# A change to a kernel

A Trainium2 kernel in raw Bass. Each change is traced through the code before it is run; then its result is given, and at the end why.

## The inputs

The reference program's inputs, by name, type and shape:

~~~text
L0_attn_x: float32 [16, 256, 128]
L0_attn_W_qkv: float32 [128, 384]
L0_attn_b_qkv: float32 [384]
L0_attn_W_out: float32 [128, 128]
L0_attn_b_out: float32 [128]
L0_ffn_ln1_g: float32 [128]
L0_ffn_ln1_b: float32 [128]
L0_ffn_attn_w: float32 [128, 128]
L0_ffn_ln2_g: float32 [128]
L0_ffn_ln2_b: float32 [128]
L0_ffn_gate_w: float32 [8, 128]
L0_ffn_gate_proj: float32 [8, 512, 128]
L0_ffn_up_proj: float32 [8, 512, 128]
L0_ffn_down_proj: float32 [8, 128, 512]
~~~

## The kernel

This version passes the check below. Parts that the changes do not touch are left out, as marked.

~~~python
import concourse.bass as bass
import concourse.mybir as mybir
from contextlib import ExitStack
import numpy as np
F32 = mybir.dt.float32
F32R = mybir.dt.float32r
BF16 = mybir.dt.bfloat16
I32 = mybir.dt.int32
U32 = mybir.dt.uint32
ALU = mybir.AluOpType
ACT = mybir.ActivationFunctionType
AX = mybir.AxisListType
B, S, D = 16, 256, 128
P = 128
NT = S // P
T = B * S
E, TOPK, INTER = 8, 2, 512
NC = INTER // P
EPS = 1e-5
# ... lines 20 to 45 stand in the diff
BQ, BK, BV, G1, B1, G2, B2 = range(256, 263)
NPAR_A = 263
WVT, WO, BOUT, AW, GW = 263, 391, 519, 647, 775
NPAR = 783
C_ID, C_TRI, C_ONE, C_IOTA8, C_BASE, C_SLOT, C_CUM = 0, 128, 256, 384, 392, 400, 424
NCON = C_CUM + E * E
def constants():
    c = np.zeros((P, NCON), np.float32)
    c[:, C_ID:C_ID + P] = np.eye(P)
    c[:, C_TRI:C_TRI + P] = np.triu(np.ones((P, P)), 1)
# ... lines 56 to 62 stand in the diff
    p = np.arange(P)[:, None, None]
    b, t = np.divmod(np.arange(TOKEN_TILES)[None, :, None], NT)
    d = ((b * P + p) * NT + t) * TOPK + np.arange(TOPK)[None, None, :]
    fill = Y_ROWS + np.arange(P)[:, None]
    return np.concatenate([d.reshape(P, -1), fill], axis=1).astype(np.int32)
NDST = TOKEN_TILES * TOPK + 1
RING = 4
# ... lines 70 to 75 stand in the diff
    w_v = weights.rearrange("p (j n) -> p j n", j=3)
    out_v = out.rearrange("b (p t) d -> b p (t d)", p=P)
    expert_rows = nc.dram_tensor("expert_rows", [X_ROWS, ROW], F32, kind="Internal").ap()
    moe_rows = nc.dram_tensor("moe_rows", [Y_ROWS, D], F32, kind="Internal").ap()
    moe_v = moe_rows.rearrange("(b p t k) d -> b p (t k d)", p=P, k=TOPK, t=NT)
    with ExitStack() as ctx:
        def sb(name, shape, dt=F32):
            return ctx.enter_context(nc.sbuf_tensor(name, shape, dt))
        def ring(name, shape, dt=F32, n=2):
            return [sb(f"{name}{i}", shape, dt) for i in range(n)]
        def sem(name):
            return ctx.enter_context(nc.semaphore(name))
        params = sb("params", [P, NPAR])
        const = sb("const", [P, NCON])
        dests = sb("dests", [P, NDST], I32)
# ... lines 91 to 94 left out
        bv_wide = sb("bv_wide", [P, P])
        b1_wide = sb("b1_wide", [P, P])
        b2_wide = sb("b2_wide", [P, P])
        minus_mean = sb("minus_mean", [P, P])
# ... lines 99 to 111 left out
        rows = sb("rows", [P, TOKEN_TILES, TOPK, ROW])
# ... lines 113 to 140 left out
        base = sb("base", [P, E])
# ... lines 142 to 147 left out
        cnt_i = sb("cnt_i", [1, E], I32)
        full_i = sb("full_i", [1, E], I32)
        cumm = sb("cumm", [1, E, E])
        cfull = sb("cfull", [1, E])
        cum = sb("cum", [1, E])
        named = sb("named", [1, E + 1])
        cnamed = sb("cnamed", [1, E])
        taken = sb("taken", [1, E + 1])
        step_e = sb("step_e", [1, E])
        done = sb("done", [1, LAST_SLOTS, E])
        donet = sb("donet", [1, LAST_SLOTS, E])
# ... lines 159 to 186 stand in the diff
        var3 = ring("var3", [P, GT])
        rs3 = ring("rs3", [P, GT])
        shift3 = ring("shift3", [P, GT])
        xs_flat = xs[:, :, :, :].rearrange("p b t d -> p (b t d)")
        xs_tile = lambda g: xs[:, g // NT, g % NT, :]
        banks = [ctx.enter_context(nc.psum_tensor(f"bank{i}", [P, 512], F32)) for i in range(8)]
        side = lambda b: 1 if b % 2 and b < 2 * FILL else 0
        in_qp, in_s, in_vo = [banks[1], banks[0]], [banks[3], banks[2]], [banks[5], banks[4]]
        in_nr = banks[7]
# ... lines 196 to 202 left out
        in_r = lambda g: (in_nr if g >= FILL - 2 else banks[6])[:, NT * A_COLS:]
# ... lines 204 to 206 left out
        in_a = lambda b: in_nr if b % 2 else banks[6] if b // 2 < FILL - 2 else banks[4] if b // 2 == FILL - 2 else banks[5]
        ps_a = lambda b: in_a(b)[:, 0:NT * A_COLS].rearrange("p (t c) -> p t c", t=NT)
        def tiles(g):
            return slice(GT * g, GT * g + GT)
        FREE = LAST_FROM
# ... lines 212 to 220 stand in the diff
                 "bsplit_zero bias_ready bq_ready wide_ready g1aw_done c_ps wa_done waT_ps waT_sb gate_ps wa_ready b2g_done "
                 "vo_ones dest_ready half_ready "
                 "k_ps q_sb v_ps v_sb s_ps max_done prob_done pT_ps pT_sb "
                 "o_ps rinv_done y_done st0_done mv0_done v0_done r0_done "
                 "sd0_done ratio_done lift_done shift0_done x1_done n1T_ps n1T_sb "
                 "a_ps h_done st2_done mv2_done v2_done r2_done c_shift_done "
                 "za_done zb_done zc_done lg_done "
# ... lines 228 to 240 stand in the diff
            return per * (i // n + 1)
        def at(q, r, first=0):
            g, left = divmod(q - r - CHUNKS // 2, CHUNKS)
            return g if left == 0 and first <= g < GROUPS else None
        def second(q, r):
            g = at(q, r)
            return g if g is not None and g >= FILL else None
# ... lines 248 to 254 stand in the diff
                lo, hi = X_LOADS[i]
                sp.dma_start(xs[:, lo:hi, :, :], x[:, lo:hi, :, :]).then_inc(x_in[i], 16)
            def load_xt(g):
                if g >= NXT:
                    sp.wait_ge(sm["v_ps"], 2 * (g - NXT) + 2)
                sp.dma_start(xT[g % NXT][:, :, :], xt[:, 2 * g:2 * g + 2, :]).then_inc(xt_in[g % NXT], 16)
            sp.dma_start(params[:, 0:NPAR_A], par[:, 0:NPAR_A]).then_inc(sm["para_in"], 16)
            def load_piece(i):
                if i >= NWR:
                    sp.wait_ge(sm["wlo_done" if i % 2 else "wlo2_done"], (i - NWR) // 2 + 1)
                sp.dma_start(w_raw[i % NWR], w_v[:, 0:2, i * WP:(i + 1) * WP]).then_inc(w_in[i % NWR], 16)
            load_xt(0)
            sp.dma_start(params[:, NPAR_A:NPAR], par[:, NPAR_A:NPAR]).then_inc(sm["par_in"], 16)
            sp.dma_start(const[:, :], con).then_inc(sm["con_in"], 16)
# ... lines 269 to 272 left out
            sp.dma_start(dests[:, :], dst).then_inc(sm["dst_in"], 16)
# ... lines 274 to 281 left out
            for i in range(12, B):
# ... lines 283 to 285 left out
            sp.wait_ge(sm["wlo_done"], B // 2)
            sp.wait_ge(sm["wlo2_done"], B // 2)
            for i in range(4):
# ... lines 289 to 298 stand in the diff
                if q == STEADY + 4:
                    load_x(4)
                for e in range(E):
# ... lines 302 to 324 stand in the diff
                if b >= YR:
                    sp.wait_ge(sm["z_done"], b - YR + 1)
                sp.dma_start(yin[b][:, :, :, :].rearrange("p t k d -> p (t k d)"), moe_v[b]
                             ).then_inc(y_in[b % YR], 16)
            for b in range(B):
                sp.wait_ge(sm["o_done"], NT * b + NT)
                sp.dma_start(out_v[b], xs[:, b, :, :].rearrange("p t d -> p (t d)")).then_inc(o_sent, 16)
            sp.wait_ge(o_sent, 16 * B)
        @block.tensor
        def _(pe):
            mm = nc.tensor.matmul
# ... lines 336 to 339 left out
            def qk(b):
                pe.wait_ge(xt_in[b // 2 % NXT], turn(b // 2, NXT))
                if b >= 2:
                    pe.wait_ge(sm["pT_sb"], b - 1 if b < 2 * FILL else b)
# ... lines 344 to 346 left out
                mm(ps_k(b), params[:, WK:WK + D], xt_of(b), start=True, stop=True).then_inc(sm["k_ps"], 1)
            def values(b):
# ... lines 349 to 353 left out
                if b >= 2:
                    pe.wait_ge(sm["y_done"], NT * (b - 1 if b < 2 * FILL else b))
                if b > 2 * FILL:
                    pe.wait_ge(sm["zb_done"], b - 2 if b % 2 else b - 3)
                mm(ps_v(b), ones[:, :], bias_split[:, :, :], start=True, stop=False)
                for t in range(NT):
                    last = mm(ps_v(b)[:, t, :], xt_of(b)[:, tok(t)], wvo[:, :], start=False, stop=(t == NT - 1))
                last.then_inc(sm["v_ps"], 1)
            def scores(b):
                pe.wait_ge(sm["q_sb"], 2 * b + 2)
                if b >= 2:
                    pe.wait_ge(sm["prob_done"], NT * (b - 1 if b < 2 * FILL else b))
                for t in range(NT):
                    last = mm(ps_s(b)[:, t * S:(t + 1) * S], qT[b % 2][:, tok(t)], kT[b % 2][:, :], start=True, stop=True)
                last.then_inc(sm["s_ps"], 1)
            def turn_prob(b):
                pe.wait_ge(sm["prob_done"], NT * b + NT)
                for kt in range(NT):
                    for t in range(NT):
                        last = nc.tensor.transpose(ps_p(b)[:, kt * S + t * P:kt * S + (t + 1) * P],
                                                   prob[b % 2][:, t, kt * P:(kt + 1) * P], ident)
                last.then_inc(sm["pT_ps"], 1)
            def context(b):
                pe.wait_ge(sm["pT_sb"], b + 1)
                pe.wait_ge(sm["v_sb"], b + 1)
                for t in range(NT):
                    for kt in range(NT):
                        last = mm(ps_o(b)[:, t, :], probT[b % 2][:, kt, tok(t)],
                                  vo[b % 2][:, kt, 0:D + 1], start=(kt == 0), stop=(kt == NT - 1))
                last.then_inc(sm["o_ps"], 1)
            def turn_n1(g):
                if g == 0:
                    pe.wait_ge(sm["wa_ready"], 1)
                elif g <= FILL - 2:
                    pe.wait_ge(sm["zb_done"], 2 * g)
                else:
                    pe.wait_ge(sm["base_done"], g)
                for j in range(GT):
                    pe.wait_ge(sm["x1_done"], GT * g + j + 1)
                    last = nc.tensor.transpose(ps_n[:, tok(j)], xs_tile(GT * g + j), ident)
                last.then_inc(sm["n1T_ps"], 1)
            def attn_w(b):
# ... lines 396 to 399 left out
                if b % 2 == 0 and g >= FILL - 2:
                    pe.wait_ge(sm["y_done"], NT * min(2 * max(g, FILL - 1) + (3 if g >= FILL - 1 else 2), B))
                for t in range(NT):
                    last = mm(ps_a(b)[:, t, :], nT[:, tok(b % 2 * NT + t)], wa[:, :], start=True, stop=True)
                last.then_inc(sm["a_ps"], 1)
            def rank(g):
# ... lines 406 to 408 left out
                pe.wait_ge(sm["zb_done"], 2 * g + 2)
                mm(ps_rt(g), tri[:, :], m[:, :, :], start=True, stop=False)
                for u in range(GT):
# ... lines 412 to 475 stand in the diff
                    pe.wait_ge(sm["tn_done"], i + 1)
                    if i == 0:
                        pe.wait_ge(sm["base_done"], FILL - 2)
                    else:
                        pe.wait_ge(sm["t32_done"], i)
                    nc.tensor.transpose(ps_x, tn[i % 2][:, :], ident).then_inc(sm["xr_ps"], 1)
# ... lines 482 to 629 left out
        def _(act):
            A = nc.scalar.activation
# ... lines 632 to 636 left out
            def query_key(b):
# ... lines 638 to 640 left out
                A(qT[b % 2][:, :], ps_q(b), ACT.Identity, bias=bq_s[:, :], scale=QSCALE).then_inc(sm["q_sb"], 1)
                A(kT[b % 2][:, :], ps_k(b), ACT.Identity, bias=col(BK)).then_inc(sm["q_sb"], 1)
            def values(b):
# ... lines 644 to 648 left out
                A(vo[b % 2][:, :, 0:D], ps_v(b), ACT.Copy).then_inc(sm["v_sb"], 1)
# ... lines 650 to 656 left out
            def prob_turned(b):
# ... lines 658 to 660 left out
                A(flat(probT[b % 2][:, :, :]), ps_p(b), ACT.Copy).then_inc(sm["pT_sb"], 1)
# ... lines 662 to 667 left out
            def n1_turned(g):
# ... lines 669 to 671 left out
                A(nT[:, :], ps_n, ACT.Copy).then_inc(sm["n1T_sb"], 1)
            def second_copy(g):
                act.wait_ge(sm["h_done"], tiles(g).stop)
                A(rows[:, tiles(g), 1, 0:D], rows[:, tiles(g), 0, 0:D], ACT.Copy).then_inc(sm["dup_done"], 1)
            def gap_exp(g):
                act.wait_ge(sm["gap_done"], g + 1)
                if g >= 2:
                    act.wait_ge(sm["wts_done"], 2 * (g - 1))
# ... lines 680 to 699 stand in the diff
                        act.wait_ge(sm["ga_done"], i - 1)
                    A(th[i % 2][:, :], ps_g(i)[:, :], ACT.Tanh, scale=0.5).then_inc(sm["th_done"], 1)
                i = tile(q, 0)
                if i is not None:
                    act.wait_ge(xr_in[i % RING], turn(i))
                    if i >= 2:
# ... lines 706 to 717 stand in the diff
                    gap_exp(g)
                g = at(q, 12, FILL - 1)
# ... lines 720 to 722 left out
                g = at(q, 13, FILL - 1)
                if g is not None:
                    n1_turned(g)
            def late(q):
                g = at(q, 0, FILL + 1)
# ... lines 728 to 750 left out
                if g is not None:
                    prob_turned(2 * g + 1)
# ... lines 753 to 759 stand in the diff
            query_key(1)
            cast(0)
# ... lines 762 to 764 left out
            A(wa_T[:, :], banks[6][:, 0:D], ACT.Copy).then_inc(sm["waT_sb"], 1)
# ... lines 766 to 850 left out
            for g in range(GROUPS):
                act.wait_ge(sm["shift3_done"], g + 1)
                act.wait_ge(sm["rs3_done"], g + 1)
                for j in range(GT):
                    b, t = 2 * g + j // NT, j % NT
                    A(xs[:, b, t, :], ps_z(b)[:, t, :], ACT.Identity,
                      bias=shift3[g % 2][:, j:j + 1], scale=rs3[g % 2][:, j:j + 1]).then_inc(sm["o_done"], 1)
        @block.vector
        def _(dve):
            V = nc.vector
            dve.wait_ge(sm["para_in"], 16)
            V.tensor_copy(bv_wide[:, :], params[:, BV:BV + 1].to_broadcast([P, P])).then_inc(sm["wide_ready"], 1)
            V.tensor_scalar(b1_wide[:, :], params[:, B1:B1 + 1].to_broadcast([P, P]), 1.0 / D, None, ALU.mult
                            ).then_inc(sm["wide_ready"], 1)
            V.tensor_copy(b2_wide[:, :], params[:, B2:B2 + 1].to_broadcast([P, P])).then_inc(sm["wide_ready"], 1)
            V.memset(minus_mean[:, :], -1.0 / D).then_inc(sm["wide_ready"], 1)
# ... lines 867 to 883 left out
            V.tensor_tensor(rest[0][:, :], bias[:, :], part_hi[:, :], ALU.subtract).then_inc(sm["bias_done"], 1)
# ... lines 885 to 892 left out
            V.tensor_tensor(rest[1][:, :], rest[0][:, :], part_mid[:, :], ALU.subtract).then_inc(sm["bias_done"], 1)
# ... lines 894 to 897 left out
            V.tensor_tensor(wa[:, 0:D], g1_aw[:, :], banks[4][:, 0:D], ALU.add).then_inc(sm["wa_done"], 1)
            V.tensor_tensor(wa[:, D:D + E], g2_gw[:, :], banks[4][:, D:D + E], ALU.add).then_inc(sm["wa_done"], 1)
            V.tensor_copy(b2_gate[:, :], banks[4][:, D + E:D + 2 * E]).then_inc(sm["b2g_done"], 1)
# ... lines 901 to 903 left out
            V.tensor_copy(base[:, :], const[:, C_BASE:C_BASE + E]).then_inc(sm["base_init"], 1)
            V.memset(named[:, :], 0.0).then_inc(sm["named_init"], 1)
            V.memset(cnamed[:, :], 0.0).then_inc(sm["named_init"], 1)
# ... lines 907 to 914 stand in the diff
                if b >= 2:
                    dve.wait_ge(sm["prob_done"], NT * (b - 1))
                V.tensor_reduce(negmax[b % 2][:, :], ps_s(b).rearrange("p (t k) -> p t k", t=NT), AX.X, ALU.max,
                                negate=True).then_inc(sm["max_done"], 1)
            def residual(b):
# ... lines 920 to 924 left out
                for t in range(NT):
                    V.scalar_tensor_tensor(xs[:, b, t, :], ps_o(b)[:, t, 0:D], rinv[b % 2][:, t:t + 1],
                                           xs[:, b, t, :], ALU.mult, ALU.add).then_inc(sm["y_done"], 1)
                for t in range(NT):
                    dve.wait_ge(sm["y_done"], NT * b + t + 1)
# ... lines 930 to 940 left out
            def x1_scale(g):
# ... lines 942 to 944 left out
                V.tensor_tensor(lift[:, :], sd0[:, 1, :], mv0[g % 2][:, :, 0], ALU.subtract).then_inc(sm["lift_done"], 1)
# ... lines 946 to 993 left out
            def choose(g):
# ... lines 995 to 999 left out
                V.tensor_tensor(gap[g % 2][:, :], top[:, :, 1], top[:, :, 0], ALU.subtract).then_inc(sm["gap_done"], 1)
# ... lines 1001 to 1010 left out
            def places(g):
# ... lines 1012 to 1021 left out
                V.tensor_tensor(base[:, :], ps_t(g), base[:, :], ALU.add).then_inc(sm["base_done"], 1)
                dve.wait_ge(sm["exp2_done"], g + 1)
                V.reciprocal(rows[:, tiles(g), 0, C_W], exp2[:, :]).then_inc(sm["wts_done"], 1)
# ... lines 1025 to 1027 left out
                                    ).then_inc(sm["place_done"], 1)
                dve.wait_ge(sm["wts_done"], 2 * g + 1)
                V.tensor_tensor(rows[:, tiles(g), 1, C_W], rows[:, tiles(g), 0, C_W], ex[g % 2][:, :], ALU.mult
# ... lines 1031 to 1046 stand in the diff
                                const[0:1, C_CUM:C_CUM + E * E].rearrange("p (a b) -> p a b", a=E), ALU.mult
                                ).then_inc(sm["plan_step"], 1)
                V.tensor_tensor(step_e[:, :], named[:, 1:E + 1], full_i[:, :], ALU.subtract).then_inc(sm["plan_step"], 1)
                dve.wait_ge(sm["plan_step"], at + 3)
                V.tensor_reduce(cfull[:, :], cumm[:, :, :], AX.X, ALU.add).then_inc(sm["plan_step"], 1)
                dve.wait_ge(sm["plan_step"], at + 5)
                V.tensor_tensor(cum[:, :], cfull[:, :], cnamed[:, :], ALU.subtract).then_inc(sm["plan_step"], 1)
                dve.wait_ge(sm["plan_step"], at + 6)
                V.tensor_tensor(done[:, 0:n, :], cum[:, :].unsqueeze(1).to_broadcast([1, n, E]),
                                const[0:1, C_SLOT:C_SLOT + n].unsqueeze(2).to_broadcast([1, n, E]),
                                ALU.is_le).then_inc(sm["plan_step"], 1)
                dve.wait_ge(sm["plan_step"], at + 7)
                V.scalar_tensor_tensor(donet[:, 0:n, :], step_e[:, :].unsqueeze(1).to_broadcast([1, n, E]), float(REGION),
                                       done[:, 0:n, :], ALU.add, ALU.mult).then_inc(sm["plan_step"], 1)
                V.tensor_reduce(eidx[:, 0:n], done[:, 0:n, :], AX.X, ALU.add).then_inc(sm["plan_step"], 1)
                dve.wait_ge(sm["plan_step"], at + 8)
                V.tensor_reduce(past[:, 0:n], donet[:, 0:n, :], AX.X, ALU.add).then_inc(sm["plan_step"], 1)
                dve.wait_ge(sm["plan_step"], at + 9)
                V.tensor_scalar(woff[:, first:first + n], eidx[:, 0:n], float(E - 1), float(INTER), ALU.min, ALU.mult
                                ).then_inc(sm["plan_done"], 1)
                dve.wait_ge(sm["plan_step"], at + 10)
                V.scalar_tensor_tensor(ereg[:, 0:n], past[:, 0:n], named[0:1, 0:1], const[0:1, C_SLOT:C_SLOT + n],
                                       ALU.add, ALU.add).then_inc(sm["plan_step"], 1)
                dve.wait_ge(sm["plan_step"], at + 11)
                V.tensor_scalar(rowoff[:, first:first + n], ereg[:, 0:n], float(PAD_ROW), None, ALU.min
# ... lines 1072 to 1100 stand in the diff
                    dve.wait_ge(sm["u_ps"], i + 1)
                    V.tensor_tensor(hid[i % 2][:, :], hid[i % 2][:, :], ps_u(i)[:, :], ALU.mult
                                    ).then_inc(sm["hid_done"], 1)
            def early(q):
# ... lines 1105 to 1108 left out
                g = at(q, 2, FILL + 1)
# ... lines 1110 to 1127 left out
            def late(q):
# ... lines 1129 to 1132 left out
                if g is not None:
                    choose(g)
                g = at(q, 19)
# ... lines 1136 to 1142 stand in the diff
            dve.wait_ge(sm["dst_in"], 16)
# ... lines 1144 to 1152 stand in the diff
            split(0)
            split(2)
            split(4)
# ... lines 1156 to 1187 left out
            variances(2)
            choose(1)
# ... lines 1190 to 1196 stand in the diff
            residual(8)
            hidden(4)
# ... lines 1199 to 1202 left out
            largest(10)
            variances(4)
            logits(2)
# ... lines 1206 to 1212 stand in the diff
                    early(q)
                    experts(q)
                late(q)
# ... lines 1216 to 1221 left out
            for b in range(B):
# ... lines 1223 to 1240 left out
            last_shift(GROUPS - 1)
        @block.gpsimd
        def _(pool):
            G = nc.gpsimd
            pool.wait_ge(sm["half_ready"], 1)
            last_row = pool.to_reg(Y_ROWS - 1)
            def send(g, i, k):
                G.indirect_dma_start(
                    out=expert_rows[:, :],
# ... lines 1250 to 1256 stand in the diff
                        out=moe_rows[:, :],
                        out_offset=bass.IndirectOffsetOnAxis(ap=xrow[i % XR][:, C_DST:C_DST + 1].bitcast(I32), axis=0),
                        in_=ysb[i % RING][:, :], in_offset=None, bounds_check=last_row, oob_is_err=False
                    ).then_inc(y_sent[i % RING], 16)
                i = tile(q, 0)
                if i is not None and i < 2 * TOKEN_TILES:
                    pool.wait_ge(sm["h_done"], i // 2 + 1)
                    pool.wait_ge(sm["n1T_ps"], i // (2 * GT) + 1)
                    at_cols = slice(i % 2 * RES, i % 2 * RES + RES)
                    G.tensor_tensor(xs_tile(i // 2)[:, at_cols], xs_tile(i // 2)[:, at_cols], rows[:, i // 2, 0, at_cols],
# ... lines 1267 to 1289 left out
            def second_root(g):
# ... lines 1291 to 1295 left out
                G.tensor_tensor(r2[g % 2][:, :], v2[g % 2][:, :], mhalf[:, 0:GT], ALU.pow
                                ).then_inc(sm["r2_done"], 1)
            def late(q):
# ... lines 1299 to 1302 left out
                g = at(q, 15)
                if g is not None:
# ... lines 1305 to 1312 stand in the diff
            split(5)
            split(7)
# ... lines 1315 to 1333 left out
            for g in range(GROUPS):
# ... lines 1335 to 1339 left out
                if g < GROUPS // 2:
                    b = 8 + 2 * g
                    pool.wait_ge(y_in[b % YR], turn(b, YR))
# ... lines 1343 to 1370 left out
~~~

## The check

Each version is built for the chip and then run in the instruction-level simulator with its race detector on. The run must end, and the outputs must be finite and agree with the reference within bounds. A version can fail by a data race, a semaphore race, a deadlock, NaN or inf, wrong values, a read of memory that it has not written, or a refusal by the build. The simulator fills memory that was never written with NaN and refuses most reads of bytes that still belong to an earlier tile. The race detector takes semaphore waits and drains, with what follows from them, as order. Queue order serves between TensorE's matmuls and transposes, except in the row-tile case below; on another engine it does not order a compute instruction's write after an earlier compute instruction's read, whatever the distance. It also counts as data races, when nothing orders them, two engines on one PSUM bank and 32-partition quadrant, reads included; two matmuls from different row tiles of one tiling mode into one bank and quadrant; and two Pool instructions in which different Q7 cores both read or both write the same 16 partitions, the cores being counted from each operand's start partition. A wait on an engine's compute instruction covers its earlier compute instructions. Most reads of SBUF or PSUM bytes last written under another tensor's name are refused, padding included.

## Change 1, to the kernel above

~~~diff
--- before.py
+++ after.py
@@ -20,26 +20,30 @@
 QSCALE = float(D) ** -0.5
 C_SHIFT, C_R, C_W, C_DST = D, D + 1, D + 2, D + 3
 ROW = D + 4
-REGION = T + P
+ROWS2 = 2 * P
+REGION = T + ROWS2
 PAD_ROW = E * REGION
-X_ROWS = PAD_ROW + P
+X_ROWS = PAD_ROW + ROWS2
 Y_ROWS = T * TOPK
-MOE_TILES = T * TOPK // P + E - 1
+PAIRS = T * TOPK // ROWS2 + E - 1
+MOE_TILES = 2 * PAIRS
 TOKEN_TILES = T // P
 RES = D // 2
 A_COLS = D + 2 * E
 GROUPS = B // 2
 GT = 2 * NT
 CHUNKS = 8
-SLOTS = 8
+SLOTS = 4
 LAST = GROUPS - 1
-LAST_FROM = SLOTS * (LAST - 1)
-LAST_SLOTS = MOE_TILES - LAST_FROM
+PLAN_FROM = 2
+LAST_PAIR = SLOTS * (LAST - PLAN_FROM)
+LAST_FROM = 2 * LAST_PAIR
+LAST_SLOTS = PAIRS - LAST_PAIR
 FILL = 5
 STEADY = CHUNKS * FILL
-TILE_FROM = STEADY
+TILE_FROM = STEADY + CHUNKS
 def plan_of(i):
-    return min(i // SLOTS + 1, LAST)
+    return min(i // (2 * SLOTS) + PLAN_FROM, LAST)
 X_LOADS = [(0, 2), (2, 4), (4, 8), (8, 12), (12, 16)]
 X_LOAD_OF = {b: i for i, (lo, hi) in enumerate(X_LOADS) for b in range(lo, hi)}
 WQ, WK = 0, 128
@@ -56,7 +60,7 @@
     c[:, C_ONE:C_ONE + P] = 1.0
     c[:, C_IOTA8:C_IOTA8 + E] = np.arange(E)
     c[:, C_BASE:C_BASE + E] = np.arange(E) * REGION
-    c[:, C_SLOT:C_SLOT + LAST_SLOTS] = np.arange(LAST_SLOTS) * P
+    c[:, C_SLOT:C_SLOT + LAST_SLOTS] = np.arange(LAST_SLOTS) * ROWS2
     c[:, C_CUM:C_CUM + E * E] = np.tril(np.ones((E, E))).reshape(-1)
     return c
 def destinations():
@@ -70,6 +74,7 @@
 YR = 8
 NWR = 12
 NWD = 8
+NWN = 4
 NXT = 3
 XR = 12
 def block_kernel(nc, x, xt, par, con, dst, weights, out):
@@ -159,28 +164,26 @@
         eidx = sb("eidx", [1, LAST_SLOTS])
         past = sb("past", [1, LAST_SLOTS])
         ereg = sb("ereg", [1, LAST_SLOTS])
-        woff = sb("woff", [1, MOE_TILES], I32)
-        rowoff = sb("rowoff", [1, MOE_TILES], I32)
+        woff = sb("woff", [1, PAIRS], I32)
+        rowoff = sb("rowoff", [1, PAIRS], I32)
         fill_at = sb("fill_at", [1, E], I32)
-        fill = sb("fill", [P, ROW])
+        fill = sb("fill", [P, 2, ROW])
         NW = E * INTER
         WP = NW // B
-        w_hi = sb("w_hi", [P, 2, NW], F32R)
-        w_lo = sb("w_lo", [P, 2, NW], F32R)
+        w_split = sb("w_split", [P, B, 2, 2, WP], F32R)
+        w_flat = w_split[:, :, :, :, :].rearrange("p i l j n -> p (i l j n)").bitcast(F32).rearrange("p (n f) -> p n f", f=4)
+        w_now = ring("w_now", [P, 2, 2, WP], F32R, n=NWN)
         wd = sb("wd", [P, NW])
-        w_raw = [wd[:, k * 2 * WP:(k + 1) * 2 * WP].rearrange("p (j n) -> p j n", j=2) for k in range(NWD)] + [
-            a[:, :, :] for a in ring("w_raw", [P, 2, WP], n=NWR - NWD)]
-        xrow = ring("xrow", [P, ROW], n=XR)
-        tn = ring("tn", [P, D])
-        t32 = ring("t32", [P, P])
-        t_hi = ring("t_hi", [P, P], F32R)
-        t_lo = ring("t_lo", [P, P], F32R)
         th = ring("th", [P, INTER])
         hid = ring("hid", [P, INTER])
-        hidT = ring("hidT", [P, INTER])
+        w_raw = [wd[:, k * 2 * WP:(k + 1) * 2 * WP].rearrange("p (j n) -> p j n", j=2) for k in range(NWD)] + [
+            a[:, :].rearrange("p (j n) -> p j n", j=2) for a in th + hid]
+        xrow = ring("xrow", [P, ROW], n=XR)
+        tn, t32 = [b2_wide, minus_mean], [bv_wide, b1_wide]
+        t_hi = ring("t_hi", [P, ROWS2], F32R)
+        t_lo = ring("t_lo", [P, ROWS2], F32R)
         ysb = ring("ysb", [P, D], n=RING)
-        YB = NT * TOPK * D
-        yin = [w_lo[:, b * YB // NW, b * YB % NW:b * YB % NW + YB].bitcast(F32).rearrange(
+        yin = [w_split[:, b, 1, :, :].rearrange("p j n -> p (j n)").bitcast(F32).rearrange(
             "p (t k d) -> p t k d", t=NT, k=TOPK) for b in range(B)]
         st3 = sb("st3", [P, GT, 6])
         mv3 = ring("mv3", [P, GT, 2])
@@ -212,9 +215,8 @@
         two = lambda i: 1 if i >= FREE and i % 2 else 0
         ps_g = lambda i: banks[two(i)]
         ps_u = lambda i: banks[2 + two(i)]
-        ps_h = lambda i: banks[4 + two(i)]
+        ps_y = lambda i: banks[4 + (1 if i >= FREE and i // 2 % 2 else 0)][:, 0:2 * D].rearrange("p (t d) -> p t d", t=2)
         ps_x = banks[6][:, 0:P]
-        ps_y = banks[6][:, P:2 * P]
         ps_z = lambda b: banks[b % 8][:, 0:NT * D].rearrange("p (t d) -> p t d", t=NT)
         ident = const[:, C_ID:C_ID + P]
         names = ("para_in par_in con_in dst_in wd_in cast_done wvo_ps wvo_copied biasv_ps bias_done "
@@ -228,13 +230,13 @@
                  "top_done topi_done onehot_done member_zero member_done gap_done ex_done exp2_done wts_done "
                  "t_ps slots_done picked_done place_done base_done base_init res_done named_init "
                  "plan_step ends_done plan_done fill_ready fill_done dup_done cr_done whi_done wlo_done wlo2_done "
-                 "tn_done xr_ps t32_done thi_done tlo_done g_ps u_ps th_done ga_done hid_done hT_ps hT_sb y_ps ysb_done "
+                 "tn_done xr_ps t32_done thi_done tlo_done g_ps u_ps th_done ga_done hid_done y_ps ysb_done "
                  "yadd_done z_done st3_done mv3_done var3_done rs3_done shift3_done o_done").split()
         sm = {n: sem(n) for n in names}
         def sems(name, n=2):
             return [sem(f"{name}{i}") for i in range(n)]
         xt_in, x_in = sems("xt_in", NXT), sems("x_in", len(X_LOADS))
-        w_in, sent = sems("w_in", NWR), sems("sent", GROUPS)
+        w_in, wn_in, sent = sems("w_in", NWR), sems("wn_in", NWN), sems("sent", GROUPS)
         xr_in, y_sent, y_in, o_sent = sems("xr_in", RING), sems("y_sent", RING), sems("y_in", YR), sem("o_sent")
         block = ctx.enter_context(nc.Block())
         def turn(i, n=RING, per=16):
@@ -248,7 +250,7 @@
         def tile(q, stage):
             i = q - TILE_FROM - stage
             return i if 0 <= i < MOE_TILES else None
-        ALL = TILE_FROM + MOE_TILES + 7
+        ALL = TILE_FROM + MOE_TILES + 8
         @block.sync
         def _(sp):
             def load_x(i):
@@ -289,10 +291,11 @@
                 cs = slice(i * NW // 4, (i + 1) * NW // 4)
                 sp.dma_start(wd[:, cs], w_v[:, 2, cs]).then_inc(sm["wd_in"], 16)
             sp.wait_ge(sm["fill_ready"], 3)
-            sp.dma_start(expert_rows[PAD_ROW:PAD_ROW + P, :], fill[:, :]).then_inc(sm["fill_done"], 16)
+            two_of = lambda rows: rows.rearrange("(p two) d -> p two d", two=2)
+            sp.dma_start(two_of(expert_rows[PAD_ROW:PAD_ROW + ROWS2, :]), fill[:, :, :]).then_inc(sm["fill_done"], 16)
             load_xt(5)
             FILL_FROM = CHUNKS * LAST + 25
-            for q in range(TILE_FROM - 2, ALL):
+            for q in range(STEADY - 2, ALL):
                 g = at(q, -7)
                 if g is not None:
                     load_xt(g)
@@ -302,23 +305,31 @@
                     if q == FILL_FROM + e // 2:
                         if e == 0:
                             sp.wait_ge(sm["ends_done"], 1)
-                        end = sp.value_load(fill_at[0:1, e:e + 1], min_val=0, max_val=X_ROWS - P)
-                        sp.dma_start(expert_rows[bass.ds(end, P), :], fill[:, :]).then_inc(sm["fill_done"], 16)
-                i = tile(q, -2)
+                        end = sp.value_load(fill_at[0:1, e:e + 1], min_val=0, max_val=X_ROWS - ROWS2)
+                        sp.dma_start(two_of(expert_rows[bass.ds(end, ROWS2), :]), fill[:, :, :]).then_inc(sm["fill_done"], 16)
+                i = tile(q, 1)
+                if i is not None:
+                    half = sp.value_load(woff[0:1, i // 2:i // 2 + 1], min_val=0, max_val=(E - 1) * INTER)
+                    if i >= NWN:
+                        sp.wait_ge(sm["u_ps"], i - NWN + 1)
+                    sp.dma_start(w_now[i % NWN][:, :, :, :].rearrange("p l j n -> p (l j n)").bitcast(F32),
+                                 w_flat[:, bass.ds(half + i % 2 * WP, WP), :].rearrange("p n f -> p (n f)")
+                                 ).then_inc(wn_in[i % NWN], 16)
+                i = tile(q, -3)
                 if i is not None:
                     k = plan_of(i)
-                    if i % SLOTS == 0 and i <= LAST_FROM:
-                        for g in range(k + 1) if k == 1 else (k,):
+                    if i % (2 * SLOTS) == 0 and i <= LAST_FROM:
+                        for g in range(k + 1) if k == PLAN_FROM else (k,):
                             sp.wait_ge(sent[g], 16 * GT * TOPK)
-                        sp.wait_ge(sm["plan_done"], 2 * k)
+                        sp.wait_ge(sm["plan_done"], 2 * (k - PLAN_FROM + 1))
                     if i == LAST_FROM:
                         sp.wait_ge(sm["fill_done"], 16 * (E + 1))
-                    at_row = sp.value_load(rowoff[0:1, i:i + 1], min_val=0, max_val=X_ROWS - P)
+                    at_row = sp.value_load(rowoff[0:1, i // 2:i // 2 + 1], min_val=0, max_val=X_ROWS - ROWS2)
                     if i >= RING:
                         sp.wait_ge(sm["tn_done"], i - RING + 1)
                     if i >= XR:
                         sp.wait_ge(y_sent[i % RING], turn(i - XR))
-                    sp.dma_start(xrow[i % XR][:, :], expert_rows[bass.ds(at_row, P), :]).then_inc(xr_in[i % RING], 16)
+                    sp.dma_start(xrow[i % XR][:, :], expert_rows[i % 2 * P:, :][bass.ds(at_row, P), :]).then_inc(xr_in[i % RING], 16)
             for r in range(RING):
                 sp.wait_ge(y_sent[r], 16 * len(range(r, MOE_TILES, RING)))
             for b in range(B):
@@ -412,64 +423,52 @@
                     last = mm(ps_rt(g)[:, u + 1:, :], ones[:, :], m[:, u:u + 1, :].to_broadcast([P, GT - u, E]),
                               start=False, stop=(u == GT - 1))
                 last.then_inc(sm["t_ps"], 1)
-            gate_reg = pe.alloc_register("gate_at")
             down_reg = pe.alloc_register("down_at")
             def at_weights(reg):
                 return pe.snap(reg).with_bounds(min_val=0, max_val=(E - 1) * INTER)
-            def gate_up(w, j, bank, i2):
-                mm(bank[:, :], t_hi[i2][:, :], w_hi[:, j, w], start=True, stop=False)
-                mm(bank[:, :], t_hi[i2][:, :], w_lo[:, j, w], start=False, stop=False)
-                return mm(bank[:, :], t_lo[i2][:, :], w_hi[:, j, w], start=False, stop=True)
+            def gate_up(j, bank, i):
+                w, hi, lo = w_now[i % NWN], t_hi[i // 2 % 2], t_lo[i // 2 % 2]
+                for c in range(2):
+                    to, cs = bank[:, c * ROWS2:(c + 1) * ROWS2], slice(c * P, (c + 1) * P)
+                    mm(to, w[:, 0, j, cs], hi[:, :], start=True, stop=False)
+                    mm(to, w[:, 1, j, cs], hi[:, :], start=False, stop=False)
+                    last = mm(to, w[:, 0, j, cs], lo[:, :], start=False, stop=True)
+                return last
             def experts(q):
-                i = tile(q, 3)
+                i = tile(q, 4)
                 if i is not None:
-                    w_gate = at_weights(gate_reg)
                     if i == 0:
-                        pe.wait_ge(sm["wlo_done"], B // 2)
-                        pe.wait_ge(sm["wlo2_done"], B // 2)
                         pe.wait_ge(sm["pT_sb"], 2 * FILL)
                         pe.wait_ge(sm["prob_done"], 2 * FILL * NT)
-                    pe.wait_ge(sm["tlo_done"], i + 1)
+                    if i % 2 == 0:
+                        pe.wait_ge(sm["tlo_done"], i + 2)
+                    pe.wait_ge(wn_in[i % NWN], turn(i, NWN))
                     two_ago = i - 2 if i >= FREE + 2 else i - 1
                     if two_ago >= 0:
                         pe.wait_ge(sm["ga_done"], two_ago + 1)
-                    gate_up(bass.ds(w_gate, INTER), 0, ps_g(i), i % 2).then_inc(sm["g_ps"], 1)
+                    gate_up(0, ps_g(i), i).then_inc(sm["g_ps"], 1)
                     if two_ago >= 0:
                         pe.wait_ge(sm["hid_done"], two_ago + 1)
-                    gate_up(bass.ds(w_gate, INTER), 1, ps_u(i), i % 2).then_inc(sm["u_ps"], 1)
-                i = tile(q, 2)
-                if i is not None:
-                    if i % SLOTS == 0 and i <= LAST_FROM:
-                        pe.wait_ge(sm["plan_done"], 2 * plan_of(i))
-                    pe.reg_load(gate_reg, woff[0:1, i:i + 1])
+                    gate_up(1, ps_u(i), i).then_inc(sm["u_ps"], 1)
                 i = tile(q, 5)
                 if i is not None:
-                    pe.reg_load(down_reg, woff[0:1, i:i + 1])
-                i = tile(q, 4)
-                if i is not None:
-                    pe.wait_ge(sm["hid_done"], i + 1)
-                    if i == 0:
-                        pe.wait_ge(sm["y_done"], 2 * FILL * NT)
-                        pe.wait_ge(sm["zb_done"], 2 * (FILL - 2) + 1)
-                    two_ago = i - 2 if i >= FREE + 2 else i - 1
-                    if two_ago >= 0:
-                        pe.wait_ge(sm["hT_sb"], two_ago + 1)
-                    for c in range(NC):
-                        last = nc.tensor.transpose(ps_h(i)[:, c * P:(c + 1) * P],
-                                                   hid[i % 2][:, c * P:(c + 1) * P], ident)
-                    last.then_inc(sm["hT_ps"], 1)
-                i = tile(q, 5)
-                if i is not None:
+                    if i % (2 * SLOTS) == 0 and i <= LAST_FROM:
+                        pe.wait_ge(sm["plan_done"], 2 * (plan_of(i) - PLAN_FROM + 1))
+                    if i % 2 == 0:
+                        pe.reg_load(down_reg, woff[0:1, i // 2:i // 2 + 1])
                     w = at_weights(down_reg)
                     if i == 0:
                         pe.wait_ge(sm["wd_in"], 64)
-                    pe.wait_ge(sm["hT_sb"], i + 1)
-                    if i >= 1:
-                        pe.wait_ge(sm["ysb_done"], i)
-                    pe.wait_ge(sm["t32_done"], min(i + 4, MOE_TILES))
-                    for c in range(NC):
-                        last = mm(ps_y, hidT[i % 2][:, c * P:(c + 1) * P],
-                                  wd[:, bass.ds(w + c * P, P)], start=(c == 0), stop=(c == NC - 1))
+                        pe.wait_ge(sm["y_done"], 2 * FILL * NT)
+                        pe.wait_ge(sm["zb_done"], 2 * (FILL - 2) + 1)
+                    pe.wait_ge(sm["hid_done"], i + 1)
+                    if i % 2 == 0 and i >= 2:
+                        pe.wait_ge(sm["ysb_done"], i - 2 if i >= FREE + 4 else i)
+                    for t in range(2):
+                        for c in range(2):
+                            last = mm(ps_y(i)[:, t, :], hid[i % 2][:, c * ROWS2 + t * P:c * ROWS2 + (t + 1) * P],
+                                      wd[:, bass.ds(w + (i % 2 * 2 + c) * P, P)],
+                                      start=(i % 2 == 0 and c == 0 and t == 0), stop=(i % 2 == 1 and c == 1 and t == 1))
                     last.then_inc(sm["y_ps"], 1)
                 i = tile(q, 1)
                 if i is not None:
@@ -680,20 +679,20 @@
                 A(ex[g % 2][:, :], gap[g % 2][:, :], ACT.Exp).then_inc(sm["ex_done"], 1)
             def experts(q):
                 i = tile(q, 6)
-                if i is not None:
+                if i is not None and i % 2:
                     act.wait_ge(sm["y_ps"], i + 1)
-                    act.wait_ge(sm["xr_ps"], min(i + 5, MOE_TILES))
-                    if i >= RING:
-                        act.wait_ge(y_sent[i % RING], turn(i) - 16)
-                    A(ysb[i % RING][:, :], ps_y, ACT.Copy, scale=xrow[i % XR][:, C_W:C_W + 1]
-                      ).then_inc(sm["ysb_done"], 1)
+                    for k in (i - 1, i):
+                        if k >= RING:
+                            act.wait_ge(y_sent[k % RING], turn(k) - 16)
+                        A(ysb[k % RING][:, :], ps_y(k)[:, k % 2, :], ACT.Copy, scale=xrow[k % XR][:, C_W:C_W + 1]
+                          ).then_inc(sm["ysb_done"], 1)
                 i = tile(q, 2)
                 if i is not None:
                     act.wait_ge(sm["xr_ps"], i + 1)
                     if i >= 2:
                         act.wait_ge(sm["tlo_done"], i - 1)
                     A(t32[i % 2][:, :], ps_x, ACT.Identity, bias=col(B2), scale=col(G2)).then_inc(sm["t32_done"], 1)
-                i = tile(q, 3)
+                i = tile(q, 4)
                 if i is not None:
                     act.wait_ge(sm["g_ps"], i + 1)
                     if i >= 2:
@@ -706,12 +705,6 @@
                         act.wait_ge(sm["xr_ps"], i - 1)
                     A(tn[i % 2][:, :], xrow[i % XR][:, 0:D], ACT.Identity, bias=xrow[i % XR][:, C_SHIFT:C_SHIFT + 1],
                       scale=xrow[i % XR][:, C_R:C_R + 1]).then_inc(sm["tn_done"], 1)
-                i = tile(q, 4)
-                if i is not None:
-                    act.wait_ge(sm["hT_ps"], i + 1)
-                    if i >= 2:
-                        act.wait_ge(sm["y_ps"], i - 1)
-                    A(hidT[i % 2][:, :], ps_h(i)[:, :], ACT.Copy).then_inc(sm["hT_sb"], 1)
             def early(q):
                 g = at(q, 18)
                 if g is not None:
@@ -753,7 +746,7 @@
                     values(2 * g + 1)
             def cast(i):
                 act.wait_ge(w_in[i % NWR], turn(i, NWR))
-                A(w_hi[:, :, i * WP:(i + 1) * WP], w_raw[i % NWR], ACT.Copy).then_inc(sm["whi_done"], 1)
+                A(w_split[:, i, 0, :, :], w_raw[i % NWR], ACT.Copy).then_inc(sm["whi_done"], 1)
             query_key(0)
             act.wait_ge(sm["wvo_ps"], 1)
             A(wvo[:, :], banks[6][:, 0:D], ACT.Copy).then_inc(sm["wvo_copied"], 1)
@@ -907,8 +900,7 @@
             V.memset(taken[:, :], 0.0).then_inc(sm["named_init"], 1)
             def split(i):
                 dve.wait_ge(sm["whi_done"], i + 1)
-                cs = slice(i * WP, (i + 1) * WP)
-                V.tensor_tensor(w_lo[:, :, cs], w_raw[i % NWR], w_hi[:, :, cs].bitcast(F32),
+                V.tensor_tensor(w_split[:, i, 1, :, :], w_raw[i % NWR], w_split[:, i, 0, :, :].bitcast(F32),
                                 ALU.subtract).then_inc(sm["wlo2_done"], 1)
             def largest(b):
                 dve.wait_ge(sm["s_ps"], b + 1)
@@ -1031,16 +1023,16 @@
                                 ).then_inc(sm["wts_done"], 1)
             PLAN = 13
             def plan_tiles(g):
-                at = PLAN * (g - 1)
+                at = PLAN * (g - PLAN_FROM)
                 last = g == LAST
-                n, first = (LAST_SLOTS, LAST_FROM) if last else (SLOTS, SLOTS * (g - 1))
+                n, first = (LAST_SLOTS, LAST_PAIR) if last else (SLOTS, SLOTS * (g - PLAN_FROM))
                 dve.wait_ge(sm["base_done"], g + 1)
                 if last:
                     V.tensor_copy(fill_at[:, :], base[0:1, :]).then_inc(sm["ends_done"], 1)
-                V.scalar_tensor_tensor(cnt_i[:, :], base[0:1, :], float(P - 1) if last else 0.0,
+                V.scalar_tensor_tensor(cnt_i[:, :], base[0:1, :], float(ROWS2 - 1) if last else 0.0,
                                        const[0:1, C_BASE:C_BASE + E], ALU.add, ALU.subtract).then_inc(sm["plan_step"], 1)
                 dve.wait_ge(sm["plan_step"], at + 1)
-                V.tensor_single_scalar(full_i[:, :], cnt_i[:, :], -P, op=ALU.bitwise_and).then_inc(sm["plan_step"], 1)
+                V.tensor_single_scalar(full_i[:, :], cnt_i[:, :], -ROWS2, op=ALU.bitwise_and).then_inc(sm["plan_step"], 1)
                 dve.wait_ge(sm["plan_step"], at + 2)
                 dve.wait_ge(sm["named_init"], 3)
                 V.tensor_tensor(cumm[:, :, :], full_i[:, :].unsqueeze(1).to_broadcast([1, E, E]),
@@ -1072,29 +1064,30 @@
                                 ).then_inc(sm["plan_done"], 1)
                 if last:
                     return
-                V.tensor_scalar(taken[:, 1:E + 1], cum[:, :], float(SLOTS * P), None, ALU.min).then_inc(sm["plan_step"], 1)
+                V.tensor_scalar(taken[:, 1:E + 1], cum[:, :], float(SLOTS * ROWS2), None, ALU.min).then_inc(sm["plan_step"], 1)
                 dve.wait_ge(sm["plan_step"], at + 12)
                 V.tensor_tensor(named[:, 0:E], named[:, 0:E], taken[:, 1:E + 1], ALU.add).then_inc(sm["named_init"], 1)
                 V.tensor_tensor(cnamed[:, :], cnamed[:, :], taken[:, 1:E + 1], ALU.add).then_inc(sm["plan_step"], 1)
-                dve.wait_ge(sm["named_init"], 2 * g + 2)
+                dve.wait_ge(sm["named_init"], 2 * (g - PLAN_FROM) + 4)
                 V.tensor_tensor(named[:, 0:E], named[:, 0:E], taken[:, 0:E], ALU.subtract).then_inc(sm["named_init"], 1)
-                dve.wait_ge(sm["named_init"], 2 * g + 3)
+                dve.wait_ge(sm["named_init"], 2 * (g - PLAN_FROM) + 5)
                 dve.wait_ge(sm["plan_step"], at + 13)
             def experts(q):
                 i = tile(q, 2)
                 if i is not None:
                     dve.wait_ge(sm["t32_done"], i + 1)
-                    if i >= 2:
-                        dve.wait_ge(sm["u_ps"], i - 1)
-                    V.tensor_copy(t_hi[i % 2][:, :], t32[i % 2][:, :]).then_inc(sm["thi_done"], 1)
+                    if i >= 4 and i % 2 == 0:
+                        dve.wait_ge(sm["u_ps"], i - 2)
+                    k, to = i // 2 % 2, slice(i % 2 * P, i % 2 * P + P)
+                    V.tensor_copy(t_hi[k][:, to], t32[i % 2][:, :]).then_inc(sm["thi_done"], 1)
                     dve.wait_ge(sm["thi_done"], i + 1)
-                    V.tensor_tensor(t_lo[i % 2][:, :], t32[i % 2][:, :], t_hi[i % 2][:, :].bitcast(F32), ALU.subtract
+                    V.tensor_tensor(t_lo[k][:, to], t32[i % 2][:, :], t_hi[k][:, to].bitcast(F32), ALU.subtract
                                     ).then_inc(sm["tlo_done"], 1)
-                i = tile(q, 3)
+                i = tile(q, 4)
                 if i is not None:
                     dve.wait_ge(sm["th_done"], i + 1)
                     if i >= 2:
-                        dve.wait_ge(sm["hT_ps"], i - 1)
+                        dve.wait_ge(sm["y_ps"], i - 1)
                     V.scalar_tensor_tensor(hid[i % 2][:, :], th[i % 2][:, :], 1.0, ps_g(i)[:, :],
                                            ALU.add, ALU.mult).then_inc(sm["ga_done"], 1)
                     dve.wait_ge(sm["ga_done"], i + 1)
@@ -1136,7 +1129,7 @@
                 if g is not None:
                     places(g)
                 g = at(q, 20)
-                if g is not None and g >= 1:
+                if g is not None and g >= PLAN_FROM:
                     plan_tiles(g)
             largest(0)
             largest(1)
@@ -1144,9 +1137,9 @@
             V.tensor_copy(rows[:, :, :, C_DST].bitcast(I32),
                           dests[:, 0:TOKEN_TILES * TOPK].rearrange("p (g k) -> p g k", k=TOPK)
                           ).then_inc(sm["dest_ready"], 1)
-            V.memset(fill[:, 0:ROW], 0.0).then_inc(sm["fill_ready"], 1)
+            V.memset(fill[:, :, :], 0.0).then_inc(sm["fill_ready"], 1)
             dve.wait_ge(sm["fill_ready"], 1)
-            V.tensor_copy(fill[:, C_DST:C_DST + 1].bitcast(I32), dests[:, NDST - 1:NDST]
+            V.tensor_copy(fill[:, :, C_DST].bitcast(I32), dests[:, NDST - 1:NDST].to_broadcast([P, 2])
                           ).then_inc(sm["fill_ready"], 2)
             dve.wait_ge(sm["gate_ps"], 1)
             V.tensor_copy(wa[:, D + E:D + 2 * E], banks[6][:, D:D + E]).then_inc(sm["wa_ready"], 1)
@@ -1190,7 +1183,6 @@
             largest(8)
             places(1)
             x1_scale(2)
-            plan_tiles(1)
             residual(7)
             largest(9)
             variances(3)
@@ -1206,7 +1198,7 @@
             choose(2)
             places(2)
             for q in range(STEADY, ALL):
-                if q < STEADY + 4:
+                if q < TILE_FROM + 4:
                     experts(q)
                     early(q)
                 else:
@@ -1250,7 +1242,7 @@
                     out_offset=bass.IndirectOffsetOnAxis(ap=place[:, i, k:k + 1], axis=0),
                     in_=rows[:, i, k, :], in_offset=None).then_inc(sent[g], 16)
             def experts(q):
-                i = tile(q, 6)
+                i = tile(q, 7)
                 if i is not None:
                     pool.wait_ge(sm["ysb_done"], i + 1)
                     G.indirect_dma_start(
@@ -1305,8 +1297,7 @@
                     second_root(g)
             def split(i):
                 pool.wait_ge(sm["whi_done"], i + 1)
-                cs = slice(i * WP, (i + 1) * WP)
-                G.tensor_tensor(w_lo[:, :, cs], w_raw[i % NWR], w_hi[:, :, cs].bitcast(F32),
+                G.tensor_tensor(w_split[:, i, 1, :, :], w_raw[i % NWR], w_split[:, i, 0, :, :].bitcast(F32),
                                 ALU.subtract).then_inc(sm["wlo_done"], 1)
             split(1)
             split(3)
~~~

### Trace

1. The hunks in order.
 - Constants: `ROWS2=256`, REGION 4352, PAIRS=32+7=39, MOE_TILES=78, SLOTS=4, LAST_PAIR=20, LAST_FROM=40, LAST_SLOTS=19, TILE_FROM=48, `plan_of`.
 - `C_SLOT` steps become 256, and `NWN=4` is new.
 - SBUF: `woff`/`rowoff` are per pair; `fill` is [P,2,ROW]; `w_split` replaces `w_hi`/`w_lo`; `w_now` is a ring of 4; `w_raw` lies partly in `th`/`hid`; `tn`/`t32` lie in setup tensors; `t_hi`/`t_lo` are 256 wide; `hidT` goes; `yin` lies in the low halves of `w_split`.
 - PSUM: `ps_h` goes, and `ps_y` moves from bank 6 to banks 4/5.
 - Semaphores: `hT_ps` and `hT_sb` go; `wn_in` comes; ALL=134.
 - SP: pair fill, w_now loads at stage 1, xrow loads at stage -3.
 - PE: weights stationary, no transpose of hid, down product over two tiles.
 - ACT: stages move, ysb is written in pairs, and the cast target changes.
 - DVE: split, plan, t_hi/t_lo and hid; `plan_tiles(1)` goes; the experts/early order changes.
 - Pool: send at stage 7, split target.

2. Planning. Can a plan name a pair that is not yet full? Plan g runs after groups 0..g, which hold 1024(g+1) rows. With at most 255 leftover rows in each of 8 experts, plan 2 has at least (3072-2040)/256=4.03, hence 5 full pairs, and needs 4. Plan 3 has 2056/256=8.03 and needs 8. Each later plan adds 4 to both sides. The last plan rounds up with `ROWS2 - 1` and has slots 20..38; 39 pairs are the maximum. `C_SLOT` has 24 columns and 19 are used. Closed.

3. Plan semaphores. `at = PLAN * (g - PLAN_FROM)` starts at 0 with plan 2. `named_init` is 3 after setup; the waits 4 and 5 follow the additions of plan 2, then 6 and 7 for plan 3. `plan_done` grows by 2 per plan, matching `2 * (k - PLAN_FROM + 1)`. `at(40,20)` gives g=2, so the loop's first trip runs plan 2 after the printed `places(2)`. Plan 7 runs at q=80. The counts agree.

4. DRAM bounds. A region holds 4096 rows plus 256 of fill, so a fill at `end` stays in its own region. `expert_rows[i % 2 * P:, :][bass.ds(at_row, P), :]` with at_row at most X_ROWS-256 ends at X_ROWS for odd i. Fills are issued at q=81..84, and tile 40 is read at q=85 behind `fill_done >= 144`. `fill_ready` reaches 3. Closed.

5. Weight addressing. `w_split` is 16 pieces of 2*2*256=1024 floats. `w_flat` counts units of 4 floats. Expert e starts at unit 512e, which is float 2048e, piece 2e; the odd tile adds 256 units, one piece. The last use, 3584+256+256, equals 4096. `w_now` has the same l, j, n order. Both DMA sides are viewed as F32, so there is no cast on the HWDGE queue. Is anything read early? SP passes both printed waits for `B // 2` on `wlo_done` and `wlo2_done`, and each split waits on its `whi_done`. Closed.

6. The `w_now` ring. Load i>=4 waits `u_ps >= i-3`, so tile i-4 has been fully read; PE had waited `turn(i-4, NWN)`, so two loads never share a semaphore in flight. Load i is issued at q=49+i; tile i-4 runs on PE at q=48+i. Tile 77 waits u_ps 74. SP reads woff for tile i after its own stage -3 waited for that plan. Closed.

7. Shared memory. Pieces 8..11 lie in `th`/`hid`; loads 12..15 reuse slots 0..3 in `wd`. ACT first writes `th` after g_ps 1; PE had waited `wn_in[0]`, whose load SP issued after both split counts. That also replaces the removed PE waits. DVE writes `hid` after th_done. `tn` and `t32` overwrite four wide setup tensors. Their readers are in lines left out; the printed writes are all in setup, and ACT's first overwrite comes at q=48, behind waits on later PE and DVE work. No late reader is printed. `yin` overwrites the low halves after SP's wait on all `y_sent`, which follows every wn_in wait through PE, ACT and Pool.

8. The gate/up product. Stationary w is [128 D, 128 inter], moving hi is [128 D, 256 tokens], output [128 inter, 256 tokens]. Does the second `start=True` in the bank damage the first half? The Trainium skill's PSUM page says first_mm clears bits, not data, over the bank; the c=0 sum is already complete. Closed. Both halves of t_hi are ready by `tlo_done >= i+2` on even i. DVE refills a half pair at j=4 after u_ps 2, so tiles 0 and 1 are read; at j=76 after 74. Right.

9. The down product. Stationary `hid` slice c*256+t*128 is [inter, 128 tokens]; moving is wd chunk i%2*2+c. Tile 0: t=0,c=0 starts and clears the bank; t=1,c=0 finds its bits clear and overwrites; tile 1 adds to both. No other start into that bank falls between. The flags are right, and ysb for k takes `[:, k%2, :]` with the weights of xrow k.

10. PSUM banks. Does bank 4 or 5 collide? Pairs below 40 use bank 4; pair 42 is first on bank 5, waiting ysb_done 42; pair 44 returns to bank 4 and waits 42, covering tiles 40 and 41. Tile 0 keeps the y_done and zb_done waits. Attention after FILL uses banks 1, 3, 5, 7. Its last group has base 60, so with the printed offset 20 it ends near q=80, while tile 41 runs on PE at q=93, behind ga_done of tile 40. The removed xr_ps/t32_done waits guarded bank 6, which ps_y has left. Closed.

11. Loop order by q. Tile i: PE gate at 52+i, ACT th and DVE hid at 52+i, PE down at 53+i, ACT ysb of pair (i-1,i) at 54+i, Pool send at 55+i. PE's down for even i wants ysb_done i, produced by ACT at 53+i in its first block, which needs y_ps i from PE at 52+i. DVE hid wants `y_ps >= i-1`, PE at 51+i. PE gate wants hid_done of tile i-1, DVE at 51+i. ysb reuse wants the send of tile i-4; for k=i-1 that is Pool q=50+i. xrow reuse wants the send of i-12, Pool 43+i against SP 45+i. The last send is q=132, below 134. No cycle.

12. SP waiting for sends. Tile 8(k-2) waits at q=29+8k for `sent[k]`; the row is needed by ACT at 32+8k. Formerly the wait was at 30+8k with ACT also at 32+8k, so Pool has the same room. Weight loads resume at the next q, three before PE needs them. Closed.

13. Build. `w_now` adds 16 KiB and the wider t_hi/t_lo 2 KiB; w_raw's four give back 8, hidT 4, tn and t32 2. Growth is about 4 KiB plus about half for fill, and the total cannot be formed. F32R operands in `w_now` arrive by an F32-view DMA from F32R values; the bytes are already rounded. The Trainium skill does not say whether the build accepts that producer.

14. Weighing. No certain fault appears. The riskiest new access is the stage-1 load into `w_now`, closed by `sp.wait_ge(sm["u_ps"], i - NWN + 1)` and PE's `wn_in` wait. What remains is a build refusal, over space or the F32R producer. The forecast is a pass.

Verdict before the run: it passes the check (chance of passing: 70 in 100).

### Result

The version passed the check. It also gave the right result on a Trainium2 chip.

## Why change 1 passed

A near version failed with a data race:

~~~text
RaceCondition: Single-core race (core 0)
WRITE(xT2) without proper synchronization with prior op WRITE(xT2) that updates xt_in2 to 32, but this WRITE only waited on xt_in2 >= 16. Both are SDMA packets (numbered per (queue, engine) ring, over the whole run, in the order their producers registered them): prior is packets on HWDGE queue of SP (qSPDynamicHW) engines 0,1,2,3,4,5,6,7,8,9,10,11,12,13,14,15 (#34 on engine 0); current is packets on HWDGE queue of SP (qSPDynamicHW) engines 0,1,2,3,4,5,6,7,8,9,10,11,12,13,14,15 (#35 on engine 0): same ring (engine 0), but no packet from #34 up to (not including) #35 carries DMB or WB, and a bit [cut]
[cut]
~~~

From that version to this one:

~~~diff
--- before.py
+++ after.py
@@ -296,5 +296,5 @@
             load_xt(5)
             FILL_FROM = CHUNKS * LAST + 25
-            for q in range(STEADY - 3, ALL):
+            for q in range(STEADY - 2, ALL):
                 g = at(q, -7)
                 if g is not None:
@@ -469,5 +469,5 @@
                             last = mm(ps_y(i)[:, t, :], hid[i % 2][:, c * ROWS2 + t * P:c * ROWS2 + (t + 1) * P],
                                       wd[:, bass.ds(w + (i % 2 * 2 + c) * P, P)],
-                                      start=(i % 2 == 0 and c == 0), stop=(i % 2 == 1 and c == 1))
+                                      start=(i % 2 == 0 and c == 0 and t == 0), stop=(i % 2 == 1 and c == 1 and t == 1))
                     last.then_inc(sm["y_ps"], 1)
                 i = tile(q, 1)
~~~

The place that broke in the near version is the start of the SP loop. `TILE_FROM` moves from 40 to 48, so the old `range(TILE_FROM - 2, ALL)` would start at 46. `for q in range(STEADY - 2, ALL)` keeps 38.

Three needs bound that start. `at(q, -7)` is a group when q+3 divides by 8: q=37 gives 5 and q=45 gives 6. Tile 0 of the `xrow` loads also falls at q=45, and `load_x(4)` at q=44. The explicit `load_xt(5)` before the loop has already loaded group 5. A start of 38 therefore gives groups 5, 6 and 7 one load each, while 46 would drop group 6, tile 0 and `load_x(4)` (not run).

The near version starts at 37 and calls `load_xt(5)` twice. Both calls write `xT[2]`, add to `xt_in[2]` and wait only for `v_ps` 6. PE reaches that count after waiting for group 2, so `xt_in2 >= 16` is known, not the 32 of the first copy. The message names exactly this: two writes of xT2, 32 needed, 16 waited on. The other hunk, the `start` flag of `ps_y`, has no part in that race; it mends a separate fault that the message does not report, a second clear of the bank at t=1 after which the odd tile would overwrite the first half instead of adding to it. The rule comes from the message and from the Trainium skill's DMA page: sharing an engine and a queue does not order two DMAs that write the same bytes; a wait on the first one's completion semaphore does.

The new weight loads hold because `sp.wait_ge(sm["u_ps"], i - NWN + 1)` frees the slot first.

The trace in hindsight. The forecast was right. Steps 6 and 9 close the main new risks: the `w_now` ring, and one clear of the `ps_y` bank per pair. The trace left a gap: neither step 1 nor any later step takes up the changed start `STEADY - 2`, the line whose neighbouring value raced. Step 12 checks SP only from the tile waits onward.

Step 7 rested on left-out lines for the readers of the reused setup tensors, and step 10 partly so for the attention banks. Step 13 left the space total and the `F32R` operand filled by DMA open; the passing build and run settle both, and the chip run gave the right result.

To carry over. When a change moves a pipeline constant that also sets where a loop starts, evaluate every stage in the loop at the first trips: each load issued once, none dropped, and none repeating a load issued by hand before the loop.
